# A change to a kernel

A Trainium2 kernel in raw Bass. Each change is traced through the code before it is run; then its result is given, and at the end why.

## The inputs

The reference program's inputs, by name, type and shape:

~~~text
x: float32 [8, 256, 128]
ctx_1024: float32 [8, 512, 128]
mask_1x1xSxS2_ff0: float32 [1, 1, 256, 512]
L0_xattn_Wq: float32 [128, 128]
L0_xattn_Wk: float32 [128, 128]
L0_xattn_Wv: float32 [128, 128]
L0_xattn_Wo: float32 [128, 128]
L0_ffn_gate_w: float32 [16, 128]
L0_ffn_bias_e: float32 [16]
L0_ffn_up_w: float32 [16, 64, 128]
L0_ffn_down_w: float32 [16, 128, 64]
L0_ffn_shared_up: float32 [256, 128]
L0_ffn_shared_down: float32 [128, 256]
L1_xattn_W: float32 [128, 256]
L1_xattn_b: float32 [128]
L1_ffn_w_router: float32 [128, 8]
L1_ffn_w_up: float32 [7, 128, 512]
L1_ffn_w_gate: float32 [7, 128, 512]
L1_ffn_w_down: float32 [7, 512, 128]
L1_ffn_ws_up: float32 [128, 512]
L1_ffn_ws_gate: float32 [128, 512]
L1_ffn_ws_down: float32 [512, 128]
L2_xattn_Wq: float32 [128, 128]
L2_xattn_bq: float32 [128]
L2_xattn_Aq: float32 [16, 128]
L2_xattn_Bq: float32 [128, 16]
L2_xattn_Wf: float32 [256, 128]
L2_xattn_bf: float32 [256]
L2_xattn_Af: float32 [16, 128]
L2_xattn_Bf: float32 [256, 16]
L2_xattn_Wp: float32 [128, 128]
L2_xattn_bp: float32 [128]
L2_xattn_Ap: float32 [16, 128]
L2_xattn_Bp: float32 [128, 16]
L2_ffn_gate: float32 [128, 8]
L2_ffn_experts_w1: float32 [8, 128, 512]
L2_ffn_experts_w2: float32 [8, 512, 128]
L2_ffn_experts_w3: float32 [8, 128, 512]
L3_xattn_Wq: float32 [128, 128]
L3_xattn_bq: float32 [128]
L3_xattn_Wk: float32 [128, 128]
L3_xattn_bk: float32 [128]
L3_xattn_Wv: float32 [128, 128]
L3_xattn_bv: float32 [128]
L3_xattn_Wo: float32 [128, 128]
L3_xattn_bo: float32 [128]
L3_ffn_expert_sel: float32 [64, 128]
L3_ffn_keys: float32 [64, 128, 128]
L3_ffn_values: float32 [64, 128, 128]
~~~

## The kernel

This version passes the check below. Parts that the changes do not touch are left out, as marked.

~~~python
from contextlib import ExitStack
import numpy as np
import concourse.bass as bass
from concourse import mybir
F32 = mybir.dt.float32
BF16 = mybir.dt.bfloat16
F16 = mybir.dt.float16
I32 = mybir.dt.int32
U32 = mybir.dt.uint32
ACT = mybir.ActivationFunctionType
ALU = mybir.AluOpType
AX = mybir.AxisListType
ds = bass.ds
P = 128
B = 8
TOK = 256
N = B * TOK
NT = N // P
TPB = TOK // P
# ... lines 20 to 22 left out
J = H // 2
# ... lines 24 to 50 left out
class Core:
    def __init__(self, nc, ctx):
# ... lines 53 to 60 left out
        self.ident_bf = self.sb("ident_bf", [P, P], BF16)
# ... lines 62 to 74 left out
        self.bank = [ctx.enter_context(nc.psum_tensor(f"bank{i}", [P, 512], F32)) for i in range(8)]
# ... lines 76 to 110 left out
def start_phase(c, arg):
    nc = c.nc
    loaded, const, moved = c.sem("x_loaded"), c.sem("const_ready"), c.sem("const_copied")
    with nc.Block() as block:
# ... lines 115 to 121 left out
        def _(pool):
            nc.gpsimd.memset(c.ident[:, :], 0.0).then_inc(const, 1)
            pool.wait_ge(const, 1)
            nc.gpsimd.affine_select(out=c.ident[:, :], in_=c.ident[:, :], compare_op=ALU.not_equal, fill=1.0,
                                    base=0, pattern=[[-1, P]], channel_multiplier=1).then_inc(const, 1)
        @block.vector
        def _(dve):
# ... lines 129 to 132 left out
            nc.vector.tensor_copy(c.ident_bf[:, :], c.ident[:, :]).then_inc(moved, 1)
# ... lines 134 to 190 left out
def attention_phase(c, layer, arg):
    nc = c.nc
    causal = layer == 2
    keys = 2 * P if causal else CTX
    kt_n = keys // P
    NA = NB = 1 if causal else 2
    SPAN = 384 if causal else 1024
    scale = float(D) ** -0.5
    tag = f"a{layer}_"
    with Phase(c, tag) as ph:
# ... lines 201 to 204 left out
        q_full = sb("q_full", [P, TOK], F32)
        k_part = sb("k_part", [P, PARTS, keys], BF16)
        q_part = sb("q_part", [P, PARTS, TOK], BF16)
        KS = sb("KS", [P, 2, J, keys], BF16)
        QS = sb("QS", [P, 2, J, TOK], BF16)
# ... lines 210 to 213 left out
        m_rows = sb("m_rows", [2 * PARTS * 4, 2, TOK], BF16)
        rsum = sb("rsum", [P, TPB, H], F32)
        oT = sb("oT", [P, 2, TOK], F32)
        attn = sb("attn", [P, TPB, P], F32)
        attnT = sb("attnT", [P, TOK], F32)
        k_dram = nc.dram_tensor(tag + "k_dram", [2, SLOTS, P, keys], BF16)
        q_dram = nc.dram_tensor(tag + "q_dram", [2, SLOTS, P, TOK], BF16)
        a_bank, b_bank, o_bank, misc, m_bank = c.bank[0:2], c.bank[2:4], c.bank[4:6], c.bank[6], c.bank[7]
        bfview = c.wb[:, :].bitcast(BF16)
        if causal:
# ... lines 224 to 237 left out
        LOADS = 16 * (5 if causal else 1)
        SETUP = 5 if causal else 7
# ... lines 240 to 254 left out
        parts_m, turned_m, rows_m = sem("parts_m"), sem("turned_m"), sem("rows_m")
# ... lines 256 to 261 left out
        def reach(eng, s, n):
            if n > 0:
                eng.wait_ge(s, n)
        def head(h):
            return h // 2, h % 2, 64 * (h % 2)
        def logits_slot(i, h):
            return (i, H - LAG + h) if h < LAG else (i + 1, h - LAG)
        LAG = 3
        GROUPS = H // 4
        WEIGH = 5 if causal else 4
# ... lines 272 to 274 left out
        with nc.Block() as block:
            @block.sync
            def _(sp):
# ... lines 278 to 291 left out
                def stack_in(b, g):
# ... lines 293 to 296 left out
                    for par in range(2):
                        rows = slice(64 * par, 64 * par + 64)
                        dst = slice(64 * par, 64 * par + QROWS)
                        for stack_of, dram in ((KS, k_dram), (QS, q_dram)):
                            slots_of = dram[p, :, rows, :].rearrange("s (d j) k -> s d j k", d=D)[:, :, 4 * g:4 * g + 4, :]
                            sp.dma_start(stack_of[dst, p, 4 * g:4 * g + 4, :], slots_of).then_inc(stack[p][g], 16)
                def aug_in(b, g):
                    p = b % 2
                    reach(sp, rows_m, 2 * b + g + 1)
# ... lines 306 to 308 left out
                if causal:
# ... lines 310 to 318 left out
                if not causal:
# ... lines 320 to 329 left out
                if not causal:
# ... lines 331 to 333 left out
                for i in range(B):
                    aug_in(i, 1)
                    if i + 3 < B:
                        reach(sp, proj_v, i + 2)
                        if not causal:
# ... lines 339 to 349 left out
            def _(pool):
# ... lines 351 to 382 left out
                if causal:
# ... lines 384 to 386 left out
                    nc.gpsimd.affine_select(out=diagonal, in_=diagonal, compare_op=ALU.is_ge, fill=-1e30,
                                            base=0, pattern=[[0, 2], [-1, P]], channel_multiplier=1).then_inc(setup_pool, 1)
                def cut(b, h):
                    reach(pool, exp_done, H * b + h + 1)
                    blocks = E[:, h % EBUFS, :].rearrange("k (n q) -> k n q", n=3)[:, 0::2, :]
                    nc.gpsimd.affine_select(out=blocks, in_=blocks, compare_op=ALU.is_ge, fill=0.0,
                                            base=0, pattern=[[0, 2], [1, P]], channel_multiplier=-1).then_inc(cut_done, 1)
                chain = Count(pool, pool_step)
                for b in range(2):
                    for op in split_k(chain, b) + split_q(chain, b):
                        op()
                    if b == 0 and not causal:
# ... lines 399 to 401 left out
                if causal:
                    cut(0, 0)
                for i in range(B):
# ... lines 405 to 407 left out
                    for h in range(1, H + 1):
                        if causal and h < H:
                            cut(i, h)
                        elif causal and i + 1 < B:
                            cut(i + 1, 0)
                        if h == LAG - 1:
# ... lines 414 to 417 left out
                        if h == LAG + 7 and i + 1 < B:
                            split_max(chain, i + 1, 0)
            @block.vector
            def _(dve):
# ... lines 422 to 424 left out
                nc.vector.memset(KS[:, :, :, :], 1.0).then_inc(rows_of_ones, 1)
                if causal:
# ... lines 427 to 451 left out
                def maximum(b, h):
# ... lines 453 to 457 left out
                    for t in range(TPB):
                        least = neg_max[:, g, t, col:col + 1]
                        if causal:
# ... lines 461 to 468 left out
                def keep_sums_at(b, it):
                    g = (it - WEIGH - kt_n) // 4
                    if not causal and (it - WEIGH - kt_n) % 4 == 0 and 0 <= g < GROUPS:
# ... lines 472 to 474 left out
                        nc.vector.tensor_copy(oT[:, G % 2, :], o_bank[G % 2][:, 0:TOK]).then_inc(kept_s, 1)
                def normalise(b, g):
                    G = GROUPS * b + g
                    reach(dve, turned_s, G + 1)
                    sums = o_bank[G % 2][:, TOK:2 * TOK].rearrange("q (t j c) -> q t j c", t=TPB, j=4)
# ... lines 480 to 489 left out
                def add_to_x(b):
                    reach(dve, out_o, b + 1)
                    xs = c.x[:, TPB * (b + 1):TPB * (b + 2), :]
                    nc.vector.tensor_tensor(xs, xs, misc[:, 0:TOK].rearrange("q (t d) -> q t d", t=TPB), ALU.add).then_inc(x_done, 1)
# ... lines 494 to 499 left out
                if not causal:
                    sum_ctx(0)
                    sum_ctx(1)
                for h in range(H - LAG + 1):
                    maximum(0, h)
                for i in range(B):
                    for h in range(1, H + 1):
# ... lines 507 to 513 left out
                        elif i + 1 < B:
                            maximum(i + 1, H - LAG)
                        if h == 9 and i > 0:
                            add_to_x(i - 1)
                        if h == 8 and i + 2 < B and not causal:
# ... lines 519 to 524 left out
            def _(act):
                def exps(b, h):
                    n = H * b + h
                    for u in range(NB):
# ... lines 529 to 531 left out
                        if causal:
# ... lines 533 to 535 left out
                def keep_k(b):
# ... lines 537 to 539 left out
                    bias = bias_qk[:, 1:2] if causal else 0.0
                    nc.scalar.activation(k_part[:, 0, :], misc[:, 0:keys], ACT.Identity, bias=bias)
                    nc.scalar.activation(k_full[:, :], misc[:, 0:keys], ACT.Identity, bias=bias).then_inc(full_k, 1)
                def keep_q(b):
# ... lines 544 to 546 left out
                    bias = bias_q[:, :] if causal else 0.0
                    nc.scalar.activation(q_part[:, 0, :], misc[:, 0:TOK], ACT.Identity, bias=bias, scale=scale)
                    nc.scalar.activation(q_full[:, :], misc[:, 0:TOK], ACT.Identity, bias=bias, scale=scale).then_inc(full_q, 1)
# ... lines 550 to 553 left out
                def keep_max(b, g):
                    reach(act, turned_m, 2 * b + g + 1)
                    reach(act, aug[(b - 1) % 2][g], 32 * ((b - 1) // 2 + 1))
                    nc.scalar.copy(m_rows[:, g, :], m_bank[:, :].bitcast(BF16)[0:2 * PARTS * 4, TOK * g:TOK * g + TOK]).then_inc(rows_m, 1)
                def keep_sums(b, g):
# ... lines 559 to 561 left out
                    nc.scalar.copy(oT[:, G % 2, :], o_bank[G % 2][:, 0:TOK]).then_inc(kept_s, 1)
                def keep_sums_at(b, it):
                    g = (it - WEIGH - kt_n) // 4
                    if causal and (it - WEIGH - kt_n) % 4 == 0 and 0 <= g < GROUPS:
                        keep_sums(b, g)
                def keep_o(b):
                    reach(act, turned_o, b + 1)
                    nc.scalar.copy(attnT[:, :], misc[:, 0:TOK]).then_inc(kept_o, 1)
                if causal:
# ... lines 571 to 580 left out
                for i in range(B):
                    for h in range(1, H + 1):
# ... lines 583 to 592 left out
                        if h == LAG + 1:
# ... lines 594 to 598 left out
                        if h == LAG + 9 and i + 1 < B:
                            keep_max(i + 1, 0)
                for it in range(H + 1, 2 * H):
                    keep_sums_at(B - 1, it)
                keep_o(B - 1)
            @block.tensor
            def _(pe):
                def project_k(b):
                    pe.wait_ge(ctx_in[b % 2], 16 * (b // 2 + 1))
                    nc.tensor.matmul(misc[:, 0:keys], w[:, 1, :], ctxT[:, b % 2, :], start=True, stop=True).then_inc(proj_k, 1)
                def project_q(b):
                    nc.tensor.matmul(misc[:, 0:TOK], w[:, 0, :], c.xnT[:, TOK * b:TOK * b + TOK], start=True, stop=True).then_inc(proj_q, 1)
                def project_v(b):
                    for t in range(kt_n):
                        out = misc[:, P * t:P * t + P]
                        last = nc.tensor.matmul(out, ctxT[:, b % 2, P * t:P * t + P], w[:, 2, :], start=True, stop=not causal)
                        if causal:
                            last = nc.tensor.matmul(out, c.ones[0:1, :], bias_row[0:1, 0, :], start=False, stop=True)
                    last.then_inc(proj_v, 1)
                def logits_qk(masked, b, h, t):
                    n = H * b + h
                    p = b % 2
                    j, _, row = head(h)
                    rows = slice(row, row + QROWS)
                    if causal:
                        reach(pe, max_done, 2 * n - 2)
                        for t in range(TPB):
                            out = a_bank[h % 2][:, P * t:P * t + P * (t + 1)]
                            last = nc.tensor.matmul(out, QS[rows, p, j, P * t:P * t + P], KS[rows, p, j, 0:P * (t + 1)], start=True, stop=True)
                        last.then_inc(logits_a, 1)
                        return
                    reach(pe, max_done, 2 * n + t - 1)
                    last = nc.tensor.matmul(a_bank[t][:, :], QS[rows, p, j, P * t:P * t + P], KS[rows, p, j, :], start=True, stop=True)
                    for m in range(PARTS if masked else 0):
                        last = nc.tensor.matmul(a_bank[t][:, :], c.ident_bf[:, :], mask_q[:, m, t, :], start=False, stop=True,
                                                skip_group_check=True)
                    last.then_inc(logits_a, 1)
                def logits_kq(masked, b, h, u):
                    n = NB * (H * b + h) + u
                    p = b % 2
                    j, _, row = head(h)
                    rows = slice(row, row + AUG)
                    reach(pe, exp_done, n - 1)
                    if causal:
                        out = b_bank[h % 2]
                        for t in range(TPB):
                            last = nc.tensor.matmul(out[:, 2 * P * t:2 * P + P * t], KS[rows, p, j, P * t:P * t + P], QS[rows, p, j, P * t:TOK],
                                                    start=True, stop=True)
                        last.then_inc(logits_b, 1)
                        return
                    for t in (2 * u, 2 * u + 1):
                        out = b_bank[u][:, TOK * (t % 2):TOK * (t % 2) + TOK]
                        last = nc.tensor.matmul(out, KS[rows, p, j, P * t:P * t + P], QS[rows, p, j, :], start=True, stop=True)
                        for m in range(PARTS if masked else 0):
                            last = nc.tensor.matmul(out, c.ident_bf[:, :], mask_k[:, m, t, :], start=False, stop=True,
                                                    skip_group_check=True)
                    last.then_inc(logits_b, 1)
                def weigh_v(b, g, k):
                    G = GROUPS * b + g
                    n = H * b + 4 * g + 4
                    if k == 0:
                        reach(pe, cut_done if causal else exp_done, n if causal else NB * n)
                        reach(pe, full_v, b + 1)
                        reach(pe, norm_done, G - 1)
                    for m in range(4):
                        h = 4 * g + m
                        first = P * k if causal else 0
                        at = 2 * P * k if causal else TOK * k
                        last = nc.tensor.matmul(o_bank[G % 2][32 * m:32 * m + PVC, first:TOK], V[:, b % 2, k, h, :],
                                                E[:, h % EBUFS, at:at + TOK - first], start=(k == 0), stop=(k == kt_n - 1))
                    if k == kt_n - 1:
                        last.then_inc(pv_done, 1)
                def turn_sums(b, g):
                    G = GROUPS * b + g
                    reach(pe, kept_s, G + 1)
                    for t in range(TPB):
                        last = nc.tensor.transpose(o_bank[G % 2][:, TOK + P * t:TOK + P * t + P], oT[:, G % 2, P * t:P * t + P], c.ident[:, :])
                    last.then_inc(turned_s, 1)
                def values_at(b, it):
                    for g in range(GROUPS):
                        k = it - WEIGH - 4 * g
                        if 0 <= k < kt_n:
# ... lines 681 to 686 stand in the diff
                    out = m_bank[:, :].bitcast(BF16)
                    for t in range(TPB):
                        last = nc.tensor.transpose(out[0:2 * PARTS * 4, TOK * g + P * t:TOK * g + P * t + P],
                                                   m_part[:, g, t, :, :, :].rearrange("q r m j -> q (r m j)"), c.ident_bf[:, :])
                    last.then_inc(turned_m, 1)
                def turn_o(b):
                    reach(pe, norm_done, GROUPS * (b + 1))
                    for t in range(TPB):
                        last = nc.tensor.transpose(misc[:, P * t:P * t + P], attn[:, t, :], c.ident[:, :])
                    last.then_inc(turned_o, 1)
                def project_o(b):
                    reach(pe, kept_o, b + 1)
                    for t in range(TPB):
                        out = misc[:, P * t:P * t + P]
                        last = nc.tensor.matmul(out, attnT[:, P * t:P * t + P], w[:, 3, :], start=True, stop=not causal)
                        if causal:
                            last = nc.tensor.matmul(out, c.ones[0:1, :], bias_row[0:1, 1, :], start=False, stop=True)
                    last.then_inc(out_o, 1)
                def heads_together(masked, b, h, ab, ah):
                    for u in range(2):
                        if u < NB and b is not None:
                            logits_kq(masked, b, h, u)
                        if u < NA and ab is not None:
                            logits_qk(masked, ab, ah, u)
                def program(masked):
                    if masked:
                        pe.wait_ge(mask_ready, 1)
                    pe.wait_ge(stack[0][0], 64)
                    for h in range(H - LAG):
                        if h == H // 2:
                            pe.wait_ge(stack[0][1], 64)
                        heads_together(masked, None, None, 0, h)
                        if h == 8:
                            turn_max(0, 0)
                    reach(pe, aug[0][0], 32)
                    heads_together(masked, 0, 0, 0, H - LAG)
                    for i in range(B):
                        for h in range(1, H + 1):
                            if h in (LAG, LAG + 8) and i + 1 < B:
                                pe.wait_ge(stack[(i + 1) % 2][(h - LAG) // 8], 64 * ((i + 1) // 2 + 1))
                            if h == 8:
                                reach(pe, aug[i % 2][1], 32 * (i // 2 + 1))
                            if h < H:
                                ab, ah = logits_slot(i, h)
                                heads_together(masked, i, h, ab if ab < B else None, ah)
                            elif i + 1 < B:
                                reach(pe, aug[(i + 1) % 2][0], 32 * ((i + 1) // 2 + 1))
# ... lines 734 to 739 stand in the diff
                                project_k(i + 2)
                            if h == 2 and i + 2 < B:
                                reach(pe, full_k, i + 3)
                                project_q(i + 2)
                            if h == LAG + 1:
                                turn_max(i, 1)
                            if h == 5 and i + 1 < B:
                                reach(pe, full_q, min(i + 3, B))
                                reach(pe, x_done, i - 1)
                                project_v(i + 1)
                            if h == 7 and i > 0:
                                reach(pe, full_v, min(i + 2, B))
                                turn_o(i - 1)
                            if h == 8 and i > 0:
                                project_o(i - 1)
                            if h == LAG + 9 and i + 1 < B:
                                turn_max(i + 1, 0)
                    for it in range(H + 1, 2 * H):
                        values_at(B - 1, it)
                    reach(pe, x_done, B - 1)
                    turn_o(B - 1)
                    project_o(B - 1)
                pe.wait_ge(loaded, LOADS)
                if causal:
                    for n, (a, b) in enumerate(((0, 0), (1, 1), (1, 2), (2, 3))):
                        last = nc.tensor.matmul(misc[:, P * n:P * n + P], lora_a[:, a, :], lora_b[:, b, :], start=True, stop=True)
                    last.then_inc(lora_done, 1)
                if causal:
                    pe.wait_ge(setup, SETUP)
                for b in range(2):
                    project_k(b)
                    reach(pe, full_k, b + 1)
                    project_q(b)
                    reach(pe, full_q, b + 1)
                project_v(0)
                pe.wait_ge(setup, SETUP)
                if causal:
                    program(False)
                else:
                    masked = pe.value_load(any_mask_i[0:1, 0:1], min_val=0, max_val=1)
                    with pe.If(masked > 0):
                        program(True)
                    with pe.Else():
                        program(False)
CHUNK = 512
NC = N // CHUNK
TPC = CHUNK // P
E0 = 16
HID0 = 8 + 2
def dense_block(c, ph, up, gate, down, weighted, router, hidden, first=0, chunks=NC):
    nc = c.nc
    tiles = len(up)
    order = list(range(weighted, tiles)) + list(range(weighted))
    RB = 3 if gate else 12
    r = ph.sb("relu", [P, RB, CHUNK], F32)
    prod = ph.sb("prod", [P, 2, CHUNK], F32)
    hT = hidden[:, 0:2 * tiles * CHUNK].rearrange("p (b i t) -> p b i t", b=2, i=tiles)
    up_bank, side_bank, down_bank = c.bank[0:2], c.bank[2:4], c.bank[4:6]
    sides = tiles if gate else weighted
    up_done, side_done, act_done, prod_done, h_done = (ph.sem(n) for n in ("up_done", "side_done", "act_done", "prod_done", "h_done"))
    down_done, x_done = ph.sem("down_done"), ph.sem("x_done")
    if gate:
        h_done = prod_done
    DOWN_AT = 1 if gate else 4
    X_AT = 3 if gate else 7
    def side_number(q, k):
        if gate:
            return tiles * q + k
        return None if order[k] >= weighted else weighted * q + k - (tiles - weighted)
    with nc.Block() as block:
        @block.sync
        def _(sp):
            router.loads(sp)
        @block.tensor
        def _(pe):
            def up_product(q, k):
                n, i = tiles * q + k, order[k]
                need(pe, act_done if not gate else prod_done, n - 1)
                rhs = c.xnT[:, CHUNK * (first + q):CHUNK * (first + q + 1)]
                nc.tensor.matmul(up_bank[n % 2][:, :], up[i], rhs, start=True, stop=True).then_inc(up_done, 1)
# ... lines 820 to 912 left out
class Router0:
# ... lines 914 to 947 left out
    def pe_weights(self, pe):
        nc, c = self.c.nc, self.c
        pe.wait_ge(self.ready, 1)
        for t in range(NT):
            out = c.bank[6 + t // 8][:, :].bitcast(BF16)[0:PARTS * E0, P * (t % 8):P * (t % 8) + P]
            last = nc.tensor.transpose(out, self.part[:, t, :, :].rearrange("p m e -> p (m e)"), c.ident_bf[:, :])
# ... lines 954 to 995 left out
        before = c.const[:, BEFORE_AT:BEFORE_AT + 16].rearrange("p (g h) -> p g h", g=4).unsqueeze(1).to_broadcast([P, NT, 4, 4])
# ... lines 997 to 1089 left out
def layer3_attention(c, arg):
    nc = c.nc
    KT = CTX // P
    with Phase(c, "a3_") as ph:
# ... lines 1094 to 1099 left out
        qT = sb("qT", [P, 2, TOK], F32)
# ... lines 1101 to 1106 left out
        probT = sb("probT", [P, KT, TOK], F32)
        headT = sb("headT", [P, TOK], F32)
# ... lines 1109 to 1126 left out
        with nc.Block() as block:
# ... lines 1128 to 1138 left out
            def _(pe):
                def project(b, p, g):
# ... lines 1141 to 1144 left out
                    nc.tensor.matmul(q_bank[:, 0:TOK], w[:, 0, :], c.xnT[:, ds(TOK * b, TOK)], start=True, stop=True).then_inc(proj_q, 1)
# ... lines 1146 to 1162 left out
                def weigh(b, p, g):
# ... lines 1164 to 1166 left out
                    for k in range(KT):
                        last = nc.tensor.matmul(o_bank[:, 0:TOK], v[:, p, k, :], probT[:, k, :], start=(k == 0), stop=(k == KT - 1))
                    last.then_inc(head_out, 1)
                def project_out(b, p, g):
                    pe.wait_ge(head_kept, b + 1)
                    for t in range(TPB):
                        last = nc.tensor.matmul(o_bank[:, TOK + P * t:TOK + P * t + P], headT[:, P * t:P * t + P], w[:, 3, :],
# ... lines 1174 to 1188 left out
            def _(act):
                def project(b, p, g):
# ... lines 1191 to 1194 left out
                    nc.scalar.activation(qT[:, p, :], q_bank[:, 0:TOK], ACT.Identity, bias=bias_q[:, :], scale=scale).then_inc(full_q, 1)
# ... lines 1196 to 1202 left out
                def step(b, p, g):
# ... lines 1204 to 1208 left out
                    nc.scalar.copy(headT[:, :], o_bank[:, 0:TOK]).then_inc(head_kept, 1)
# ... lines 1210 to 1218 left out
            def _(dve):
# ... lines 1220 to 1228 left out
                def step(b, p, g):
# ... lines 1230 to 1241 left out
                    for t in range(TPB):
                        xs = c.x[:, ds(TPB * b + TPB + t, 1), :].rearrange("p o d -> p (o d)")
                        last = nc.vector.scalar_tensor_tensor(out=xs, in0=o_bank[:, TOK + P * t:TOK + P * t + P], scalar=inverse[:, p, t:t + 1],
# ... lines 1245 to 1265 left out
        self.before = {1: 0, 2: NT, 3: 3 * NT}[layer]
# ... lines 1267 to 1745 left out
def kernel(**inputs):
# ... lines 1747 to 1751 left out
    out = nc.dram_tensor("out", (B, TOK, P), F32, kind="ExternalOutput").ap()
# ... lines 1753 to 1755 left out
~~~

## The check

Each version is built for the chip and then run in the instruction-level simulator with its race detector on. The run must end, and the outputs must be finite and agree with the reference within bounds. A version can fail by a data race, a semaphore race, a deadlock, NaN or inf, wrong values, a read of memory that it has not written, or a refusal by the build. The simulator fills memory that was never written with NaN and refuses most reads of bytes that still belong to an earlier tile.

## Change 1, to the kernel above

~~~diff
--- before.py
+++ after.py
@@ -681,6 +681,11 @@
                             weigh_v(b, g, k)
                         if it == 4 * g + TURN:
                             turn_sums(b, g)
+                def fill(i, h):
+                    if causal and h % 4 in (3, 0) and not (h in (3, 4) and i == 0):
+                        reach(pe, rows_m, 2 * i + 1 + (1 if h > LAG + 1 else 0))
+                        for _ in range(3):
+                            nc.tensor.matmul(m_bank[:, TOK:TOK + P], c.ident_bf[:, :], c.ident_bf[:, :], start=True, stop=True)
                 def turn_max(b, g):
                     reach(pe, parts_m, 2 * b + g + 1)
                     reach(pe, rows_m, 2 * (b - 1) + g + 1)
@@ -734,6 +739,7 @@
                                 heads_together(masked, i + 1, 0, i + 1, H - LAG)
                             for b, it in slots(i, h):
                                 values_at(b, it)
+                            fill(i, h)
                             if h == 1 and i + 2 < B:
                                 reach(pe, x_done, i - 1)
                                 reach(pe, full_v, i + 1)
~~~

### Trace

1. The diff has two hunks.
 - Hunk 1 adds `fill(i, h)` on TensorE, causal only. It waits on `rows_m`, then issues three bf16 matmuls of `c.ident_bf` into `m_bank[:, TOK:TOK + P]` (bank 7), with no increment.
 - Hunk 2 calls `fill(i, h)` after `values_at` and before `turn_max` in the same trip.

2. Shapes and legality. The output is [128, 128] fp32, columns 256..383, bytes 1024..1535 of the 2 KiB bank. Both operands are [128, 128] bf16 in SBUF, and PSUM is the legal target. `c.ident_bf` is written in `start_phase` and already used by `turn_max`. The output columns are read nowhere in the printed lines, so their values do not matter.

3. Overlap with the live data in bank 7. `turn_max` writes the bf16 view at `TOK * g + P * t`, columns 0..511, bytes 0..1023. The bytes are disjoint. `start=True` clears written-bits over the whole bank, but the Trainium skill (PSUM page) states that only bits are cleared, not data. The transposes accumulate nothing, so no partial sum can be lost.

4. Same bank, two engines: can a fill write while ScalarE's `keep_max` reads? The skill's PSUM rule counts disjoint columns of one bank as a collision, so every fill needs an order against the latest `keep_max`. H is 16 (two stack groups of four j, two heads each), so h is 3, 4, 7, 8, 11, 12, 15, 16. `turn_max(i, 1)` is issued at h=4 and `turn_max(i + 1, 0)` at h=12, both after the fill of that trip.

5. Trip i=0: h=3, 4 are skipped. At h=7, 8, 11, 12 the wait is `rows_m` >= 2, so `keep_max(0, 1)` has finished. Trip i=3: h=3, 4 wait for 7, which is `keep_max(3, 0)`, the latest turned. h=7 to 12 wait for 8, `keep_max(3, 1)`. These close exactly.

6. h=15 and 16 look short. For i=3, `turn_max(4, 0)` went out at h=12 and its reader raises `rows_m` to 9, yet the fill waits only for 8. At h=16 PE first runs `reach(pe, aug[(i + 1) % 2][0], ...)`. SP's `aug_in(4, 0)` issues after `reach(sp, rows_m, 2 * b + g + 1)` = 9, so h=16 is closed.

7. h=15 has no such wait. It does run `logits_kq(i, 15)` before the fill, with `reach(pe, exp_done, n - 1)`, n = 16*3+15 = 63, hence 62. The pool's `reach(pool, exp_done, H * b + h + 1)` shows that 62 means head 13 of batch 3 is done. ScalarE calls `keep_max(i + 1, 0)` at the end of its h=12 trip. The lines placing `exps` are left out, but h=13 as its trip follows from the loop starting at 1 and the pool's same count.

8. Does a later ScalarE increment cover the earlier read? The skill states that ScalarE is strict FIFO. `keep_k` gives the same shape: the first activation reads `misc` without an increment, the second raises `full_k`, and `project_q` then overwrites `misc`. Head 13's increment therefore follows the bank 7 read, and h=15 is ordered for every i below 7. For i=7 nothing is turned at h=12, and 16 is the last `rows_m` value.

9. Next direction: `turn_max(i, 1)` at h=4 follows the fill on TensorE. Matmuls start and complete in program order by the skill, so `turned_m` also covers the fill, and ScalarE starts after it. Three writes to one range on the same queue are ordered likewise.

10. Deadlock: fill(i, 7) asks for 2i+2. PE already demands `aug[i % 2][1]` at h=8, which needs that same value. The work delayed between the two places is `turn_o(i - 1)` at h=7. A cycle would need `keep_max(i, 1)` to sit behind `keep_o(i - 1)` on ScalarE. The body of its `h == LAG + 1` block is left out; that block is h=4, matching PE's turn. Its printed needs, `turned_m` and `aug` of batch i-1, are met before PE reaches h=7. No cycle appears in what is printed.

11. At the phase end, the last fill (i=7, h=16) precedes `project_o(B - 1)` and its `out_o` increment on the same queue. Later use of bank 7 begins with TensorE.

12. Weighing: the riskiest access is the h=15 write into bank 7 beside `keep_max(i + 1, 0)`. It is closed by `reach(pe, exp_done, n - 1)` together with ScalarE's order. The remaining doubt is the left-out ScalarE schedule. The forecast is a pass.

Verdict before the run: it passes the check (chance of passing: 85 in 100).

### Result

The version passed the check. It also gave the right result on a Trainium2 chip.

## Why change 1 passed

A near version failed with a data race:

~~~text
RaceCondition: Single-core race (core 0)
WRITE(a2_KS) without proper synchronization with prior op READ(a2_KS) which is PE instruction #2333, but this WRITE is only synchronized with PE instructions through #2299. The current op is SDMA packets on HWDGE queue of SP (qSPDynamicHW) engines 0,1,2,3,4,5 (#283 on engine 0).
Prior Instruction I-14536 :  PE Matmult out=[dt.float32@bank7_set+256:[[512, 128], [1, 256]]] in=[dt.bfloat16@a2_KS_set:[[4096, 128], [1, 256]], dt.bfloat16@ident_bf_set:[[128, 128], [1, 128]]] start_tensor_calc=True stop_tensor_calc=True tile_size=(128, 128) tile_position=(0, 0) 
[cut]
~~~

From that version to this one:

~~~diff
--- before.py
+++ after.py
@@ -685,6 +685,6 @@
                     if causal and h % 4 in (3, 0) and not (h in (3, 4) and i == 0):
                         reach(pe, rows_m, 2 * i + 1 + (1 if h > LAG + 1 else 0))
-                        for _ in range(2):
-                            nc.tensor.matmul(m_bank[:, TOK:2 * TOK], c.ident_bf[:, :], KS[:, i % 2, 0, :], start=True, stop=True)
+                        for _ in range(3):
+                            nc.tensor.matmul(m_bank[:, TOK:TOK + P], c.ident_bf[:, :], c.ident_bf[:, :], start=True, stop=True)
                 def turn_max(b, g):
                     reach(pe, parts_m, 2 * b + g + 1)
~~~

The easiest break was an operand that another queue rewrites. `fill` has no increment of its own, so nothing signals that its reads are over except a later PE increment. The near version read `KS[:, i % 2, 0, :]`. The message names a PE Matmult into `bank7_set+256` with `a2_KS_set` as an input, and an SP DMA write of `a2_KS` ordered only through PE #2299, while the read is #2333. That DMA is likely the refill `sp.dma_start(stack_of[dst, p, 4 * g:4 * g + 4, :], slots_of)`. Its wait is in left-out lines.

In this version both operands are `c.ident_bf[:, :]`. Its only printed write is the `tensor_copy` in `start_phase`, so no refill meets the read.

The other risk is bank 7. The PSUM page makes a TensorE write beside a ScalarE read of one bank and quadrant a collision even at disjoint columns. `reach(pe, rows_m, 2 * i + 1 + (1 if h > LAG + 1 else 0))` puts fills from h=3 to h=12 behind the latest `keep_max`. At h=16 `reach(pe, aug[(i + 1) % 2][0], ...)` does so. At h=15 the cover is likely `reach(pe, exp_done, n - 1)`, since the placement of `exps` is not printed. The same page says `start=True` clears bits, not data, and the bf16 transposes never accumulate.

The trace in hindsight. The forecast was right. Steps 4 to 8 decided it by ordering each fill against `keep_max`. The recount agrees: waits of 2 for i=0, 7 and 8 for i=3, `aug_in(4, 0)` at 9, `exp_done` 62 for head 13. The message's partition step 4096 = 2 · 8 · 256 confirms J=8, so H=16.

Step 2 names the writer of `c.ident_bf` but does not ask whether a later DMA rewrites an operand, the fault of the near version. Steps 7 and 8 rest on the left-out place of `exps`; step 10 on the left-out ScalarE block; step 11 guesses the next user of bank 7. The passing run settles the doubts about deadlock and reported races. The chip run shows a right result there.

To carry over. When filler matmuls without an increment are added, check for each operand whether another queue rewrites it behind a wait that covers only earlier PE instructions, and check the whole output bank against readers on other engines.
